# Bilinear field-pair interactions and a three-layer MLP over gathered embeddings

A Trainium2 kernel in raw Bass, and a series of changes to it. Each change is traced through the code, then its result is given.

The kernel processes four tiles of 512 samples, and Pool, PE and ACT walk one static list, `EVENTS`, while DVE and SP loop over the tiles. Pool gathers embedding rows, PE transposes each pair of fields into `x_ps`, and ACT copies the result to `e_t` and, rearranged, to `quad_t`. For each of 128 units per tile PE multiplies pair weights by embeddings into `main_ps`, and DVE multiplies the result by the partner embeddings into `prod`. Pool folds most rounds of four units by accumulating DMA, PE reduces them with selector matmuls into `z_ps`, and ACT moves each group of eight rounds to `z_sb`, to which SP adds the context rows for the MLP. All order between engines comes from counting semaphores such as `evicted`, `mains`, `products`, `dma_folded`, `reduced` and `z_out`.

## The inputs

The reference program's inputs, by name, type and shape:

~~~text
dense_ctx: float32 [2048, 16]
ids: int32 [2048, 32]
tbl_0: float32 [125000, 64]
tbl_1: float32 [1000, 64]
tbl_2: float32 [1000, 64]
tbl_3: float32 [1000, 64]
tbl_4: float32 [12500, 64]
tbl_5: float32 [1250, 64]
tbl_6: float32 [12500, 64]
tbl_7: float32 [1250, 64]
tbl_8: float32 [1250, 64]
tbl_9: float32 [1000, 64]
tbl_10: float32 [1000, 64]
tbl_11: float32 [125000, 64]
tbl_12: float32 [12500, 64]
tbl_13: float32 [125000, 64]
tbl_14: float32 [12500, 64]
tbl_15: float32 [1000, 64]
tbl_16: float32 [1000, 64]
tbl_17: float32 [12500, 64]
tbl_18: float32 [12500, 64]
tbl_19: float32 [12500, 64]
tbl_20: float32 [1250, 64]
tbl_21: float32 [12500, 64]
tbl_22: float32 [1000, 64]
tbl_23: float32 [1000, 64]
tbl_24: float32 [1250, 64]
tbl_25: float32 [1000, 64]
tbl_26: float32 [1000, 64]
tbl_27: float32 [1000, 64]
tbl_28: float32 [1250, 64]
tbl_29: float32 [1250, 64]
tbl_30: float32 [1250, 64]
tbl_31: float32 [1000, 64]
W_top1: float32 [512, 512]
b_top1: float32 [512]
W_top2: float32 [512, 256]
b_top2: float32 [256]
W_top3: float32 [256, 1]
L0_rec_w: float32 [496, 64, 64]
~~~

## The kernel

This version passes the check below.

~~~python
from contextlib import ExitStack
import concourse.bass as bass
from concourse import mybir
BATCH, FIELDS, EMBED, CTX = 2048, 32, 64, 16
HID1, HID2 = 512, 256
P = 128
TILE = 512
TILES = BATCH // TILE
SUBS = TILE // P
DUOS, QUADS = FIELDS // 2, FIELDS // 4
HALF, BLOCK = EMBED // 2, 32
PAIRS = FIELDS * (FIELDS - 1) // 2
KTILES = 4
MLP_STEPS = HID1 // P + HID2 // P + 1
GATHERS = 16 * 2 * SUBS
def pair_index(i, j):
    return i * (FIELDS - 1) - i * (i - 1) // 2 + j - i - 1
def order_pieces():
    pieces = []
    for m in range(DUOS - 1, 1, -1):
        if m % 2 == 0:
            pieces.append(("duo", m, m + 1))
        pieces += [("low", m, q) for q in range(QUADS - 1, m // 2, -1)]
    pieces.insert(len(pieces) - 2, ("duo", 0, 1))
    return pieces + [("low", m, q) for q in range(QUADS - 1, 0, -1) for m in (1, 0)]
SECOND = {"duo": "twin", "low": "high"}
PIECES = order_pieces()
ROUND = 4
ROUNDS = 2 * len(PIECES) // ROUND
UNITS = []
for _r in range(ROUNDS):
    _two = PIECES[2 * _r:2 * _r + 2]
    UNITS += _two + [(SECOND[_k], _a, _b) for _k, _a, _b in _two]
NUNIT = len(UNITS)
def duos_of(u):
    kind, m, q = UNITS[u]
    return (m, q) if kind in ("duo", "twin") else (m, 2 * q, 2 * q + 1)
def moved_of(u):
    kind, m, q = UNITS[u]
    return (m, q) if kind in ("duo", "twin") else (m,)
FIRST_OF_DUO = [min(u for u in range(NUNIT) if m in duos_of(u)) for m in range(DUOS)]
FINAL_OF_DUO = [max(u for u in range(NUNIT) if m in moved_of(u)) for m in range(DUOS)]
FINAL_OF_QUAD = [max((u for u, (k, _, q) in enumerate(UNITS) if k == "high" and q == Q), default=-1) for Q in range(QUADS)]
ROUNDS_KT = ROUNDS // KTILES
W_PARTS = [(a, min(a + 16, NUNIT)) for a in (0, 1, 3, 6, 10, 15, 21)] + [(a, a + 20) for a in (28, 48, 68, 88, 108)]
W_PARTS = [(a, b) for (a, _), (b, _) in zip(W_PARTS, W_PARTS[1:] + [(NUNIT, 0)])]
MAIN = 3
P_SLOTS = 12
PAST = 2
LAG = 4
E_SLOTS = 6
Q_SLOTS = 8
G_SLOTS = 6
FULL = [r for r in range(ROUNDS) if all(PIECES[2 * r + h][0] == "low" for h in range(2))]
DMA_FOLDS = FULL
DVE_FOLDS = []
POOL_GATHERS = 4
def z_row(u, x, n):
    r, p = divmod(u, ROUND)
    kt, rr = divmod(r, ROUNDS_KT)
    return kt * P + 32 * (2 * (p % 2) + x) + 4 * rr + n + (2 if UNITS[u][0] == "twin" else 0)
def w1_rows():
    rows, ctx = [0] * (KTILES * P), 0
    for u, (kind, m, q) in enumerate(UNITS):
        for x in range(2):
            for n in range(4 if kind in ("low", "high") else 2):
                if kind == "twin" and n == x:
                    rows[z_row(u, x, n)] = PAIRS + ctx
                    ctx += 1
                elif kind == "twin":
                    k = q if x == 0 else m
                    rows[z_row(u, x, n)] = pair_index(2 * k, 2 * k + 1)
                else:
                    rows[z_row(u, x, n)] = pair_index(2 * m + x, 2 * q + n if kind == "duo" else 4 * q + n)
    return rows
W1_ROWS = w1_rows()
CTX_ROWS = [[(z % P, W1_ROWS[z] - PAIRS) for z in range(kt * P, kt * P + P) if W1_ROWS[z] >= PAIRS] for kt in range(KTILES)]
DUO_ROUNDS = (-8, -6, -4, -2, 0, 2, 4, 6, 8, 10, 12, 14, 16, 18, 20, 22)
MLP_ROUNDS = (3, 5, 7, 9, 11, 13, 15)
def order_events():
    due = {}
    for t in range(TILES):
        for j, r in enumerate(DUO_ROUNDS):
            m = DUOS - 1 - j
            at = t * NUNIT + ROUND * r if t else min(FIRST_OF_DUO[m] - (j > 6), ROUND * (r + 1) if j > 12 else NUNIT)
            due.setdefault(at, []).append(("duo", t, m))
        if t:
            for n, r in enumerate(MLP_ROUNDS):
                due.setdefault(t * NUNIT + ROUND * r, []).append(("mlp", t - 1, n))
    ev = []
    for t in range(TILES):
        for u in range(NUNIT):
            ev += due.get(t * NUNIT + u, [])
            ev.append(("unit", t, u))
            if u % ROUND == LAG - 1:
                r = t * ROUNDS + u // ROUND - PAST
                if r >= 0:
                    ev.append(("reduce", r // ROUNDS, r % ROUNDS))
                    if r % ROUNDS_KT == ROUNDS_KT - 1:
                        ev.append(("z", r // ROUNDS, r % ROUNDS // ROUNDS_KT))
    ev += [("reduce", TILES - 1, ROUNDS - k) for k in range(PAST, 0, -1)] + [("z", TILES - 1, KTILES - 1)]
    return ev + [("mlp", TILES - 1, n) for n in range(MLP_STEPS)]
EVENTS = order_events()
EVICTED = {}
for _e in EVENTS:
    if _e[0] in ("duo", "mlp"):
        EVICTED[_e] = len(EVICTED) + 1
def dlrm_tower(nc, const, ids, wsrc, w1, w2, w3, b1, b2, ctx_t, tables, out):
    F32, I32 = mybir.dt.float32, mybir.dt.int32
    ALU, ACT = mybir.AluOpType, mybir.ActivationFunctionType
    LOW, UP = slice(0, EMBED), slice(EMBED, P)
    with ExitStack() as stack:
        def sb(name, shape, dt=F32):
            return stack.enter_context(nc.sbuf_tensor(name, shape, dt))
        def sem(name):
            return stack.enter_context(nc.semaphore(name))
        const_sb = sb("const_sb", [P, const.shape[1]])
        ident = const_sb[:, 0:P]
        sel_duo = const_sb[:, P:P + 62]
        sel_quad = const_sb[:, P + 62:P + 122]
        idx = sb("idx", [P, TILES, FIELDS * SUBS], I32)
        emb = sb("emb", [P, G_SLOTS, SUBS, P])
        e_t = sb("e_t", [P, E_SLOTS, TILE])
        quad_t = sb("quad_t", [P, Q_SLOTS, 2, TILE])
        w_sb = sb("w_sb", [P, NUNIT, P])
        prod = sb("prod", [P, 2 * P_SLOTS, TILE])
        y_sb = sb("y_sb", [1, TILE])
        z_sb = sb("z_sb", [P, KTILES, TILE])
        h1 = sb("h1", [P, HID1 // P, TILE])
        h2 = sb("h2", [P, HID2 // P, TILE])
        w1_sb = sb("w1_sb", [P, KTILES, HID1])
        w2_sb = sb("w2_sb", [P, HID1 // P, HID2])
        w3_sb = sb("w3_sb", [P, HID2 // P])
        b1_sb = sb("b1_sb", [P, HID1 // P])
        b2_sb = sb("b2_sb", [P, HID2 // P])
        main_ps = stack.enter_context(nc.psum_tensor("main_ps", [P, 2 * MAIN, TILE], F32))
        z_ps = stack.enter_context(nc.psum_tensor("z_ps", [P, TILE], F32))
        x_ps = stack.enter_context(nc.psum_tensor("x_ps", [P, TILE], F32))
        const_in = sem("const_in")
        mlp_in = sem("mlp_in")
        ctx_in = sem("ctx_in")
        idx_in = [sem("idx_first"), sem("idx_rest")]
        w_in = [sem(f"w_in{k}") for k in range(len(W_PARTS))]
        gathered = [sem(f"gathered{s}") for s in range(G_SLOTS)]
        transposed = sem("transposed")
        evicted = sem("evicted")
        mains = sem("mains")
        products = sem("products")
        folded = sem("folded")
        dma_folded = [sem(f"dma_folded{k}") for k in range(3)]
        reduced = sem("reduced")
        z_out = sem("z_out")
        mlp_ps = sem("mlp_ps")
        y_out = sem("y_out")
        block = stack.enter_context(nc.Block())
        def duo_number(t, m):
            return DUOS * t + DUOS - 1 - m
        def e_duo(t, m, n=1):
            s = duo_number(t, m) % E_SLOTS
            return e_t[:, s:s + n, :]
        def quad_slot(t, q):
            return ((QUADS - 1) * t + QUADS - 1 - q) % Q_SLOTS
        def mlp_bank(t, n):
            return main_ps[:, n, :] if t == TILES - 1 and n < 2 * MAIN else x_ps[:, :]
        @block.gpsimd
        def _(pool):
            pool.wait_ge(idx_in[0], 16)
            pool.nop(nofuse=True)
            def gather(n, k):
                t, m = n // DUOS, DUOS - 1 - n % DUOS
                if n == DUOS and k == 0:
                    pool.wait_ge(idx_in[1], 16)
                    pool.nop(nofuse=True)
                if n >= G_SLOTS and k == 0:
                    pool.wait_ge(transposed, n - G_SLOTS + 1)
                    pool.nop(nofuse=True)
                odd, s = divmod(k, SUBS)
                f = 2 * m + odd
                pool.indirect_dma_start(
                    out=emb[:, n % G_SLOTS, s, odd * EMBED:(odd + 1) * EMBED], out_offset=None,
                    in_=tables[f], in_offset=bass.IndirectOffsetOnAxis(
                        ap=idx[:, t, f * SUBS + s:f * SUBS + s + 1], axis=0),
                ).then_inc(gathered[n % G_SLOTS], 16)
            def fold(t, r):
                n = len(DMA_FOLDS) * t + DMA_FOLDS.index(r)
                s = 2 * ((NUNIT * t + ROUND * r) % P_SLOTS)
                pool.wait_ge(products, NUNIT * t + ROUND * (r + 1))
                pool.nop(nofuse=True)
                pool.dma_start(prod[:, s:s + 4, :].rearrange("p a n -> p (a n)"), prod[:, s + 4:s + 8, :].rearrange("p a n -> p (a n)"),
                               accum_op=ALU.add).then_inc(dma_folded[n % 3], 16)
            todo = [(n, k) for n in range(TILES * DUOS) for k in range(2 * SUBS)]
            seen = G_SLOTS
            for kind, t, n in EVENTS:
                if kind == "duo":
                    seen = duo_number(t, n) + 1 + G_SLOTS
                elif kind == "unit" and n % ROUND == ROUND - 1:
                    room = len([g for g in todo if g[0] < seen])
                    for _ in range(min(room, POOL_GATHERS if t or n > 10 * ROUND else room)):
                        gather(*todo.pop(0))
                    if n // ROUND in DMA_FOLDS:
                        fold(t, n // ROUND)
            for s in range(G_SLOTS):
                pool.wait_ge(gathered[s], GATHERS * (TILES * DUOS // G_SLOTS))
        @block.sync
        def _(sp):
            sp.dma_start(idx[:, 0, :], ids[:, 0, :]).then_inc(idx_in[0], 16)
            sp.dma_start(const_sb[:, :], const).then_inc(const_in, 16)
            for k, (a, b) in enumerate(W_PARTS):
                sp.dma_start(w_sb[:, a:b, :], wsrc[:, a:b, :]).then_inc(w_in[k], 16)
                if k == 6:
                    sp.dma_start(idx[:, 1:, :], ids[:, 1:, :]).then_inc(idx_in[1], 16)
            for dst, src in ((w1_sb, w1), (w2_sb, w2)):
                sp.dma_start(dst[:, :, :], src).then_inc(mlp_in, 16)
            for dst, src in ((w3_sb, w3), (b1_sb, b1), (b2_sb, b2)):
                sp.dma_start(dst[:, :], src).then_inc(mlp_in, 16)
            for t in range(TILES):
                for kt in range(KTILES):
                    if CTX_ROWS[kt]:
                        sp.wait_ge(z_out, KTILES * t + kt + 1)
                    for row, f in CTX_ROWS[kt]:
                        sp.dma_start(z_sb[row:row + 1, kt, :], ctx_t[f:f + 1, t * TILE:(t + 1) * TILE]).then_inc(ctx_in, 16)
                if t > 0:
                    sp.wait_ge(evicted, EVICTED["mlp", t - 1, MLP_STEPS - 1])
                    sp.dma_start(out[:, (t - 1) * TILE:t * TILE], y_sb[:, :]).then_inc(y_out, 16)
            sp.wait_ge(evicted, EVICTED["mlp", TILES - 1, MLP_STEPS - 1])
            sp.dma_start(out[:, (TILES - 1) * TILE:], y_sb[:, :]).then_inc(y_out, 16)
            sp.wait_ge(y_out, 16 * TILES)
        @block.tensor
        def _(pe):
            def transpose_duo(t, m):
                n = duo_number(t, m)
                pe.wait_ge(gathered[n % G_SLOTS], GATHERS * (n // G_SLOTS + 1))
                before = EVICTED["duo", t, m] - 1
                if before:
                    pe.wait_ge(evicted, before)
                for s in range(SUBS):
                    last = nc.tensor.transpose(x_ps[:, s * P:(s + 1) * P], emb[:, n % G_SLOTS, s, :], ident)
                last.then_inc(transposed, 1)
            def main_products(t, u):
                kind, m, q = UNITS[u]
                for d in range(DUOS):
                    if FIRST_OF_DUO[d] == u:
                        pe.wait_ge(evicted, EVICTED["duo", t, d])
                for k, (a, _) in enumerate(W_PARTS):
                    if t == 0 and u == a:
                        pe.wait_ge(w_in[k], 16)
                done = NUNIT * t + u - MAIN + 1
                if done > 0:
                    pe.wait_ge(products, done)
                slot = 2 * ((NUNIT * t + u) % MAIN)
                even, odd = (e_duo(t, m + 1), e_duo(t, m)) if kind == "twin" else (e_duo(t, m), e_duo(t, m))
                nc.tensor.matmul(main_ps[:, slot, :], w_sb[LOW, u, :], even[LOW, 0, :], start=True, stop=True)
                nc.tensor.matmul(main_ps[:, slot + 1, :], w_sb[UP, u, :], odd[UP, 0, :], start=True, stop=True)\
                  .then_inc(mains, 1)
            def reduce_round(t, r):
                kt = r // ROUNDS_KT
                if r % ROUNDS_KT == 0 and KTILES * t + kt > 0:
                    pe.wait_ge(z_out, KTILES * t + kt)
                pe.wait_ge(products, NUNIT * t + ROUND * (r + 1))
                if r in DVE_FOLDS:
                    pe.wait_ge(folded, len(DVE_FOLDS) * t + DVE_FOLDS.index(r) + 1)
                if r in DMA_FOLDS:
                    n = len(DMA_FOLDS) * t + DMA_FOLDS.index(r)
                    pe.wait_ge(dma_folded[n % 3], 16 * (n // 3 + 1))
                rr = r % ROUNDS_KT
                for p in range(2 if r in DVE_FOLDS or r in DMA_FOLDS else ROUND):
                    kind, slot = UNITS[ROUND * r + p][0], 2 * ((NUNIT * t + ROUND * r + p) % P_SLOTS)
                    for x in range(2):
                        g = 2 * (p % 2) + x
                        if kind in ("low", "high"):
                            lhs = sel_quad[:, 28 - 4 * rr:60 - 4 * rr]
                        else:
                            s = 2 * rr + (kind == "twin")
                            lhs = sel_duo[:, 30 - 2 * s:62 - 2 * s]
                        last = nc.tensor.matmul(z_ps[32 * g:32 * g + 32, :], lhs, prod[:, slot + x, :], start=(rr == 0 and p < 2),
                                                stop=(rr == ROUNDS_KT - 1 and p >= 2 - 2 * (r in DVE_FOLDS or r in DMA_FOLDS)))
                last.then_inc(reduced, 1)
            def mlp(t, n):
                bank = mlp_bank(t, n)
                if t == 0 and n == 0:
                    pe.wait_ge(mlp_in, 5 * 16)
                if n == 0:
                    pe.wait_ge(ctx_in, 16 * CTX * (t + 1))
                pe.wait_ge(evicted, EVICTED["mlp", t, 0] - 1 if t == TILES - 1 and n else EVICTED["mlp", t, n] - 1)
                if t == TILES - 1:
                    pe.wait_ge(products, NUNIT * TILES)
                if n < HID1 // P:
                    w, x, m = w1_sb, z_sb, n
                elif n < MLP_STEPS - 1:
                    w, x, m = w2_sb, h1, n - HID1 // P
                else:
                    w, x, m = w3_sb, h2, 0
                depth = HID2 // P if x is h2 else KTILES
                for k in range(depth):
                    if n == 0 and k in (0, KTILES - 1):
                        pe.wait_ge(z_out, KTILES * (t + 1) - (k == 0))
                    if n == HID1 // P:
                        pe.wait_ge(evicted, EVICTED["mlp", t, k])
                    if x is h2:
                        pe.wait_ge(evicted, EVICTED["mlp", t, HID1 // P + k])
                        lhs, dst = w3_sb[:, k:k + 1], bank[0:1, :]
                    else:
                        lhs, dst = w[:, k, m * P:(m + 1) * P], bank[:, :]
                    last = nc.tensor.matmul(dst, lhs, x[:, k, :], start=(k == 0), stop=(k == depth - 1))
                last.then_inc(mlp_ps, 1)
            pe.wait_ge(const_in, 16)
            for kind, t, n in EVENTS:
                if kind == "duo":
                    transpose_duo(t, n)
                elif kind == "unit":
                    main_products(t, n)
                elif kind == "reduce":
                    reduce_round(t, n)
                elif kind == "mlp":
                    mlp(t, n)
        @block.vector
        def _(dve):
            for t in range(TILES):
                for u, (kind, m, q) in enumerate(UNITS):
                    n = NUNIT * t + u
                    dve.wait_ge(mains, n + 1)
                    if n >= P_SLOTS:
                        dve.wait_ge(reduced, (n - P_SLOTS) // ROUND + 1)
                    if kind == "twin":
                        e_q = e_duo(t, q, 2)
                    elif kind == "duo":
                        e_q = e_duo(t, q).to_broadcast([P, 2, TILE])
                    else:
                        h = int(kind == "high")
                        e_q = quad_t[:, quad_slot(t, q), h:h + 1, :].to_broadcast([P, 2, TILE])
                    slot, s = 2 * (n % MAIN), 2 * (n % P_SLOTS)
                    nc.vector.tensor_tensor(prod[:, s:s + 2, :], main_ps[:, slot:slot + 2, :], e_q, ALU.mult)\
                      .then_inc(products, 1)
                    if u % ROUND == 1 and n >= ROUND and (u // ROUND - 1) % ROUNDS in DVE_FOLDS:
                        dve.wait_ge(products, n - 1)
                        s = 2 * ((n - ROUND - 1) % P_SLOTS)
                        low, high = prod[:, s:s + ROUND, :], prod[:, s + ROUND:s + 2 * ROUND, :]
                        nc.vector.tensor_tensor(low, low, high, ALU.add).then_inc(folded, 1)
            if ROUNDS - 1 in DVE_FOLDS:
                dve.wait_ge(products, NUNIT * TILES)
                s = 2 * ((NUNIT * TILES - ROUND) % P_SLOTS)
                low, high = prod[:, s:s + ROUND, :], prod[:, s + ROUND:s + 2 * ROUND, :]
                nc.vector.tensor_tensor(low, low, high, ALU.add).then_inc(folded, 1)
        @block.scalar
        def _(act):
            def keep_duo(t, m):
                act.wait_ge(transposed, duo_number(t, m) + 1)
                past = duo_number(t, m) - E_SLOTS
                if past >= 0:
                    act.wait_ge(products, NUNIT * (past // DUOS) + FINAL_OF_DUO[DUOS - 1 - past % DUOS] + 1)
                q = m // 2
                if q > 0:
                    gone, r = divmod((QUADS - 1) * t + QUADS - 1 - q - Q_SLOTS, QUADS - 1)
                    if gone >= 0 and m % 2:
                        act.wait_ge(products, NUNIT * gone + FINAL_OF_QUAD[QUADS - 1 - r] + 1)
                    for h in range(2):
                        for x in range(2):
                            rows, to = EMBED * x + HALF * h, EMBED * (m % 2) + BLOCK * x
                            nc.scalar.activation(quad_t[to:to + BLOCK, quad_slot(t, q), h, :], x_ps[rows:rows + HALF, :], ACT.Copy)
                nc.scalar.activation(e_duo(t, m)[:, 0, :], x_ps[:, :], ACT.Copy).then_inc(evicted, 1)
            def z_tile(t, kt):
                act.wait_ge(reduced, ROUNDS * t + ROUNDS_KT * (kt + 1))
                if kt == 0 and t > 0:
                    act.wait_ge(mlp_ps, MLP_STEPS * (t - 1) + HID1 // P)
                nc.scalar.activation(z_sb[:, kt, :], z_ps[:, :], ACT.Copy).then_inc(z_out, 1)
            def mlp(t, n):
                if t == 0 and n == 0:
                    act.wait_ge(mlp_in, 5 * 16)
                act.wait_ge(mlp_ps, MLP_STEPS * t + n + 1)
                bank = mlp_bank(t, n)
                if n < HID1 // P:
                    ins = nc.scalar.activation(h1[:, n, :], bank[:, :], ACT.Relu, bias=b1_sb[:, n:n + 1])
                elif n < MLP_STEPS - 1:
                    m = n - HID1 // P
                    ins = nc.scalar.activation(h2[:, m, :], bank[:, :], ACT.Relu, bias=b2_sb[:, m:m + 1])
                else:
                    if t > 0:
                        act.wait_ge(y_out, 16 * t)
                    ins = nc.scalar.activation(y_sb[:, :], bank[0:1, :], ACT.Copy)
                ins.then_inc(evicted, 1)
            for kind, t, n in EVENTS:
                if kind == "duo":
                    keep_duo(t, n)
                elif kind == "z":
                    z_tile(t, n)
                elif kind == "mlp":
                    mlp(t, n)
def kernel(**inputs):
    import numpy as np
    import concourse.bacc as bacc
    from concourse.bass_utils import run_bass_kernel_spmd
    nc = bacc.Bacc("TRN2", target_bir_lowering=False, num_devices=1)
    a = {k: np.asarray(v) for k, v in inputs.items()}
    const = np.zeros((P, P + 122), np.float32)
    const[:, :P] = np.eye(P, dtype=np.float32)
    const[:EMBED, P + 30] = 1
    const[EMBED:, P + 31] = 1
    for n in range(4):
        const[BLOCK * n:BLOCK * n + BLOCK, P + 62 + 28 + n] = 1
    pair = a["L0_rec_w"]
    w = np.zeros((P, NUNIT, P), np.float32)
    for u, (kind, m, q) in enumerate(UNITS):
        for x in range(2):
            rows = slice(EMBED * x, EMBED * x + EMBED)
            if kind == "duo":
                for n in range(2):
                    w[rows, u, EMBED * n:EMBED * n + EMBED] = pair[pair_index(2 * m + x, 2 * q + n)]
            elif kind == "twin":
                if x == 0:
                    w[rows, u, EMBED:] = pair[pair_index(2 * q, 2 * q + 1)]
                else:
                    w[rows, u, :EMBED] = pair[pair_index(2 * m, 2 * m + 1)].T
            else:
                h = HALF * (kind == "high")
                for n in range(4):
                    w[rows, u, BLOCK * n:BLOCK * n + BLOCK] = pair[pair_index(2 * m + x, 4 * q + n)][:, h:h + HALF]
    arrays = {
        "const": const,
        "ids": a["ids"].reshape(TILES, SUBS, P, FIELDS).transpose(2, 0, 3, 1).reshape(P, TILES, FIELDS * SUBS),
        "w": w,
        "w1": a["W_top1"][W1_ROWS].reshape(KTILES, P, HID1).transpose(1, 0, 2),
        "w2": a["W_top2"].reshape(HID1 // P, P, HID2).transpose(1, 0, 2),
        "w3": a["W_top3"].reshape(HID2 // P, P).T,
        "b1": a["b_top1"].reshape(HID1 // P, P).T,
        "b2": a["b_top2"].reshape(HID2 // P, P).T,
        "ctx": a["dense_ctx"].T,
    }
    for f in range(FIELDS):
        arrays[f"tbl_{f}"] = a[f"tbl_{f}"]
    arrays = {f"in_{k}": np.ascontiguousarray(v) for k, v in arrays.items()}
    ap = {k: nc.dram_tensor(k, v.shape, mybir.dt.from_np(v.dtype), kind="ExternalInput").ap()
          for k, v in arrays.items()}
    out = nc.dram_tensor("out_y", (1, BATCH), mybir.dt.float32, kind="ExternalOutput").ap()
    dlrm_tower(nc, ap["in_const"], ap["in_ids"], ap["in_w"], ap["in_w1"], ap["in_w2"], ap["in_w3"], ap["in_b1"],
               ap["in_b2"], ap["in_ctx"], [ap[f"in_tbl_{f}"] for f in range(FIELDS)], out)
    r = run_bass_kernel_spmd(nc, [arrays], core_ids=[0])
    return r.results[0]["out_y"].reshape(BATCH, 1)
~~~

## The check

Each version is built for the chip and then run in the instruction-level simulator with its race detector on. The run must end, and the outputs must be finite and agree with the reference within bounds. A version can fail by a data race (a PSUM bank conflict among them), a semaphore race, a deadlock, NaN or inf, wrong values, a read of memory that it has not written, or a refusal by the build. The simulator fills memory that was never written with NaN and refuses most reads of bytes that still belong to an earlier tile.

## Change 1, to the kernel above

~~~diff
--- before.py
+++ after.py
@@ -42,11 +42,11 @@
 FINAL_OF_DUO = [max(u for u in range(NUNIT) if m in moved_of(u)) for m in range(DUOS)]
 FINAL_OF_QUAD = [max((u for u, (k, _, q) in enumerate(UNITS) if k == "high" and q == Q), default=-1) for Q in range(QUADS)]
 ROUNDS_KT = ROUNDS // KTILES
-W_PARTS = [(a, min(a + 16, NUNIT)) for a in (0, 1, 3, 6, 10, 15, 21)] + [(a, a + 20) for a in (28, 48, 68, 88, 108)]
-W_PARTS = [(a, b) for (a, _), (b, _) in zip(W_PARTS, W_PARTS[1:] + [(NUNIT, 0)])]
+W_SLOTS, W_PART = 64, 8
+W_PARTS = W_SLOTS // W_PART
 MAIN = 3
-P_SLOTS = 12
-PAST = 2
+P_SLOTS = 16
+PAST = 3
 LAG = 4
 E_SLOTS = 6
 Q_SLOTS = 8
@@ -122,7 +122,7 @@
         emb = sb("emb", [P, G_SLOTS, SUBS, P])
         e_t = sb("e_t", [P, E_SLOTS, TILE])
         quad_t = sb("quad_t", [P, Q_SLOTS, 2, TILE])
-        w_sb = sb("w_sb", [P, NUNIT, P])
+        w_sb = sb("w_sb", [P, W_SLOTS, P])
         prod = sb("prod", [P, 2 * P_SLOTS, TILE])
         y_sb = sb("y_sb", [1, TILE])
         z_sb = sb("z_sb", [P, KTILES, TILE])
@@ -140,7 +140,7 @@
         mlp_in = sem("mlp_in")
         ctx_in = sem("ctx_in")
         idx_in = [sem("idx_first"), sem("idx_rest")]
-        w_in = [sem(f"w_in{k}") for k in range(len(W_PARTS))]
+        w_in = [sem(f"w_in{k}") for k in range(W_PARTS)]
         gathered = [sem(f"gathered{s}") for s in range(G_SLOTS)]
         transposed = sem("transposed")
         evicted = sem("evicted")
@@ -205,25 +205,29 @@
         def _(sp):
             sp.dma_start(idx[:, 0, :], ids[:, 0, :]).then_inc(idx_in[0], 16)
             sp.dma_start(const_sb[:, :], const).then_inc(const_in, 16)
-            for k, (a, b) in enumerate(W_PARTS):
-                sp.dma_start(w_sb[:, a:b, :], wsrc[:, a:b, :]).then_inc(w_in[k], 16)
-                if k == 6:
-                    sp.dma_start(idx[:, 1:, :], ids[:, 1:, :]).then_inc(idx_in[1], 16)
+            def load_weights(n):
+                if n >= W_PARTS:
+                    sp.wait_ge(mains, W_PART * (n - W_PARTS + 1))
+                a, s = W_PART * n % NUNIT, W_PART * (n % W_PARTS)
+                sp.dma_start(w_sb[:, s:s + W_PART, :], wsrc[:, a:a + W_PART, :]).then_inc(w_in[n % W_PARTS], 16)
+            for n in range(W_PARTS):
+                load_weights(n)
+            sp.dma_start(idx[:, 1:, :], ids[:, 1:, :]).then_inc(idx_in[1], 16)
             for dst, src in ((w1_sb, w1), (w2_sb, w2)):
                 sp.dma_start(dst[:, :, :], src).then_inc(mlp_in, 16)
             for dst, src in ((w3_sb, w3), (b1_sb, b1), (b2_sb, b2)):
                 sp.dma_start(dst[:, :], src).then_inc(mlp_in, 16)
-            for t in range(TILES):
-                for kt in range(KTILES):
-                    if CTX_ROWS[kt]:
-                        sp.wait_ge(z_out, KTILES * t + kt + 1)
-                    for row, f in CTX_ROWS[kt]:
-                        sp.dma_start(z_sb[row:row + 1, kt, :], ctx_t[f:f + 1, t * TILE:(t + 1) * TILE]).then_inc(ctx_in, 16)
-                if t > 0:
-                    sp.wait_ge(evicted, EVICTED["mlp", t - 1, MLP_STEPS - 1])
-                    sp.dma_start(out[:, (t - 1) * TILE:t * TILE], y_sb[:, :]).then_inc(y_out, 16)
-            sp.wait_ge(evicted, EVICTED["mlp", TILES - 1, MLP_STEPS - 1])
-            sp.dma_start(out[:, (TILES - 1) * TILE:], y_sb[:, :]).then_inc(y_out, 16)
+            for kind, t, n in EVENTS:
+                if kind == "unit" and n % W_PART == W_PART - 1 and NUNIT * t + n + W_SLOTS < NUNIT * TILES:
+                    load_weights((NUNIT * t + n) // W_PART + W_PARTS)
+                elif kind == "z":
+                    if CTX_ROWS[n]:
+                        sp.wait_ge(z_out, KTILES * t + n + 1)
+                    for row, f in CTX_ROWS[n]:
+                        sp.dma_start(z_sb[row:row + 1, n, :], ctx_t[f:f + 1, t * TILE:(t + 1) * TILE]).then_inc(ctx_in, 16)
+                elif kind == "mlp" and n == MLP_STEPS - 1:
+                    sp.wait_ge(evicted, EVICTED["mlp", t, n])
+                    sp.dma_start(out[:, t * TILE:(t + 1) * TILE], y_sb[:, :]).then_inc(y_out, 16)
             sp.wait_ge(y_out, 16 * TILES)
         @block.tensor
         def _(pe):
@@ -241,16 +245,16 @@
                 for d in range(DUOS):
                     if FIRST_OF_DUO[d] == u:
                         pe.wait_ge(evicted, EVICTED["duo", t, d])
-                for k, (a, _) in enumerate(W_PARTS):
-                    if t == 0 and u == a:
-                        pe.wait_ge(w_in[k], 16)
+                if u % W_PART == 0:
+                    n = (NUNIT * t + u) // W_PART
+                    pe.wait_ge(w_in[n % W_PARTS], 16 * (n // W_PARTS + 1))
                 done = NUNIT * t + u - MAIN + 1
                 if done > 0:
                     pe.wait_ge(products, done)
                 slot = 2 * ((NUNIT * t + u) % MAIN)
                 even, odd = (e_duo(t, m + 1), e_duo(t, m)) if kind == "twin" else (e_duo(t, m), e_duo(t, m))
-                nc.tensor.matmul(main_ps[:, slot, :], w_sb[LOW, u, :], even[LOW, 0, :], start=True, stop=True)
-                nc.tensor.matmul(main_ps[:, slot + 1, :], w_sb[UP, u, :], odd[UP, 0, :], start=True, stop=True)\
+                nc.tensor.matmul(main_ps[:, slot, :], w_sb[LOW, u % W_SLOTS, :], even[LOW, 0, :], start=True, stop=True)
+                nc.tensor.matmul(main_ps[:, slot + 1, :], w_sb[UP, u % W_SLOTS, :], odd[UP, 0, :], start=True, stop=True)\
                   .then_inc(mains, 1)
             def reduce_round(t, r):
                 kt = r // ROUNDS_KT
~~~

The change turns `w_sb` into a ring of 64 slots that `load_weights` refills in parts of eight, moves the SP queue onto `EVENTS`, and raises `P_SLOTS` to 16 and `PAST` to 3. Two things are to be checked: whether each `w_sb` part is overwritten only after the matmuls that read it, and whether each `dma_folded` semaphore has at most one unconfirmed fold in flight.

`load_weights(n)` for n of 8 and above waits for `mains` at 8 * (n - 7), then overwrites the slots of part n - 8. A unit increments `mains` on its second matmul, and TensorE matmuls complete in program order, so both halves of every unit of that part have been read. No part is overwritten early.

Fold n increments `dma_folded[n % 3]`. `FULL` begins 2, 4, 5, 7, 8, 9, 11, 12, 13, 14, so folds 6 and 9 of tile 0 are rounds 11 and 14 and share `dma_folded[0]`. Pool waits for `products` at 60 before fold 9. With `P_SLOTS` at 16 those products needed `reduced` only at 11, rounds 0 to 10. With `PAST` at 3 PE reduces round 11 after unit 59, and Pool's `transposed` waits name only transposes before unit 59.

Fold 9 can therefore start while PE's wait for fold 6, at 48, is pending. The Trainium skill's page "DMA: Bandwidth & Descriptors" says that a later DMA's increments can fill an earlier one's count. The wait can pass before fold 6 has landed: a semaphore race.

Verdict: it fails with a semaphore race.

Result: the version failed with a semaphore race.

~~~text
SemaphoreRace: Pool (I-529) increments semaphore 124:dma_folded0 from 48 to 64 and is not ordered after PE (I-2571)'s wait for it >= 48, which can be met by Pool (I-478) (incremented it to 48) and also by this update: on hardware the wait may pass after either.
~~~

## Change 2, to the kernel above

~~~diff
--- before.py
+++ after.py
@@ -40,6 +40,7 @@
     return (m, q) if kind in ("duo", "twin") else (m,)
 FIRST_OF_DUO = [min(u for u in range(NUNIT) if m in duos_of(u)) for m in range(DUOS)]
 FINAL_OF_DUO = [max(u for u in range(NUNIT) if m in moved_of(u)) for m in range(DUOS)]
+FIRST_OF_QUAD = [min((u for u, (k, _, q) in enumerate(UNITS) if k == "low" and q == Q), default=-1) for Q in range(QUADS)]
 FINAL_OF_QUAD = [max((u for u, (k, _, q) in enumerate(UNITS) if k == "high" and q == Q), default=-1) for Q in range(QUADS)]
 ROUNDS_KT = ROUNDS // KTILES
 W_PARTS = [(a, min(a + 16, NUNIT)) for a in (0, 1, 3, 6, 10, 15, 21)] + [(a, a + 20) for a in (28, 48, 68, 88, 108)]
@@ -48,7 +49,7 @@
 P_SLOTS = 12
 PAST = 2
 LAG = 4
-E_SLOTS = 6
+E_SLOTS = 8
 Q_SLOTS = 8
 G_SLOTS = 6
 FULL = [r for r in range(ROUNDS) if all(PIECES[2 * r + h][0] == "low" for h in range(2))]
@@ -75,8 +76,8 @@
     return rows
 W1_ROWS = w1_rows()
 CTX_ROWS = [[(z % P, W1_ROWS[z] - PAIRS) for z in range(kt * P, kt * P + P) if W1_ROWS[z] >= PAIRS] for kt in range(KTILES)]
-DUO_ROUNDS = (-8, -6, -4, -2, 0, 2, 4, 6, 8, 10, 12, 14, 16, 18, 20, 22)
-MLP_ROUNDS = (3, 5, 7, 9, 11, 13, 15)
+DUO_ROUNDS = (-9, -7, -5, -3, -1, 1, 3, 5, 7, 9, 11, 13, 15, 17, 19, 21)
+MLP_ROUNDS = (4, 6, 8, 10, 12, 14, 16)
 def order_events():
     due = {}
     for t in range(TILES):
@@ -124,10 +125,10 @@
         quad_t = sb("quad_t", [P, Q_SLOTS, 2, TILE])
         w_sb = sb("w_sb", [P, NUNIT, P])
         prod = sb("prod", [P, 2 * P_SLOTS, TILE])
-        y_sb = sb("y_sb", [1, TILE])
         z_sb = sb("z_sb", [P, KTILES, TILE])
         h1 = sb("h1", [P, HID1 // P, TILE])
         h2 = sb("h2", [P, HID2 // P, TILE])
+        y_sb = h1[0:1, 0, :]
         w1_sb = sb("w1_sb", [P, KTILES, HID1])
         w2_sb = sb("w2_sb", [P, HID1 // P, HID2])
         w3_sb = sb("w3_sb", [P, HID2 // P])
@@ -143,6 +144,7 @@
         w_in = [sem(f"w_in{k}") for k in range(len(W_PARTS))]
         gathered = [sem(f"gathered{s}") for s in range(G_SLOTS)]
         transposed = sem("transposed")
+        kept = sem("kept")
         evicted = sem("evicted")
         mains = sem("mains")
         products = sem("products")
@@ -221,9 +223,9 @@
                         sp.dma_start(z_sb[row:row + 1, kt, :], ctx_t[f:f + 1, t * TILE:(t + 1) * TILE]).then_inc(ctx_in, 16)
                 if t > 0:
                     sp.wait_ge(evicted, EVICTED["mlp", t - 1, MLP_STEPS - 1])
-                    sp.dma_start(out[:, (t - 1) * TILE:t * TILE], y_sb[:, :]).then_inc(y_out, 16)
+                    sp.dma_start(out[:, (t - 1) * TILE:t * TILE], y_sb).then_inc(y_out, 16)
             sp.wait_ge(evicted, EVICTED["mlp", TILES - 1, MLP_STEPS - 1])
-            sp.dma_start(out[:, (TILES - 1) * TILE:], y_sb[:, :]).then_inc(y_out, 16)
+            sp.dma_start(out[:, (TILES - 1) * TILE:], y_sb).then_inc(y_out, 16)
             sp.wait_ge(y_out, 16 * TILES)
         @block.tensor
         def _(pe):
@@ -240,7 +242,10 @@
                 kind, m, q = UNITS[u]
                 for d in range(DUOS):
                     if FIRST_OF_DUO[d] == u:
-                        pe.wait_ge(evicted, EVICTED["duo", t, d])
+                        if d > 1:
+                            pe.wait_ge(kept, (DUOS - 2) * t + DUOS - d)
+                        else:
+                            pe.wait_ge(evicted, EVICTED["duo", t, d])
                 for k, (a, _) in enumerate(W_PARTS):
                     if t == 0 and u == a:
                         pe.wait_ge(w_in[k], 16)
@@ -327,6 +332,8 @@
                         e_q = e_duo(t, q).to_broadcast([P, 2, TILE])
                     else:
                         h = int(kind == "high")
+                        if FIRST_OF_QUAD[q] == u:
+                            dve.wait_ge(evicted, EVICTED["duo", t, 2 * q])
                         e_q = quad_t[:, quad_slot(t, q), h:h + 1, :].to_broadcast([P, 2, TILE])
                     slot, s = 2 * (n % MAIN), 2 * (n % P_SLOTS)
                     nc.vector.tensor_tensor(prod[:, s:s + 2, :], main_ps[:, slot:slot + 2, :], e_q, ALU.mult)\
@@ -348,16 +355,18 @@
                 past = duo_number(t, m) - E_SLOTS
                 if past >= 0:
                     act.wait_ge(products, NUNIT * (past // DUOS) + FINAL_OF_DUO[DUOS - 1 - past % DUOS] + 1)
+                last = nc.scalar.activation(e_duo(t, m)[:, 0, :], x_ps[:, :], ACT.Copy)
                 q = m // 2
                 if q > 0:
+                    last.then_inc(kept, 1)
                     gone, r = divmod((QUADS - 1) * t + QUADS - 1 - q - Q_SLOTS, QUADS - 1)
                     if gone >= 0 and m % 2:
                         act.wait_ge(products, NUNIT * gone + FINAL_OF_QUAD[QUADS - 1 - r] + 1)
                     for h in range(2):
                         for x in range(2):
                             rows, to = EMBED * x + HALF * h, EMBED * (m % 2) + BLOCK * x
-                            nc.scalar.activation(quad_t[to:to + BLOCK, quad_slot(t, q), h, :], x_ps[rows:rows + HALF, :], ACT.Copy)
-                nc.scalar.activation(e_duo(t, m)[:, 0, :], x_ps[:, :], ACT.Copy).then_inc(evicted, 1)
+                            last = nc.scalar.activation(quad_t[to:to + BLOCK, quad_slot(t, q), h, :], x_ps[rows:rows + HALF, :], ACT.Copy)
+                last.then_inc(evicted, 1)
             def z_tile(t, kt):
                 act.wait_ge(reduced, ROUNDS * t + ROUNDS_KT * (kt + 1))
                 if kt == 0 and t > 0:
@@ -368,15 +377,15 @@
                     act.wait_ge(mlp_in, 5 * 16)
                 act.wait_ge(mlp_ps, MLP_STEPS * t + n + 1)
                 bank = mlp_bank(t, n)
+                if n == 0 and t > 0:
+                    act.wait_ge(y_out, 16 * t)
                 if n < HID1 // P:
                     ins = nc.scalar.activation(h1[:, n, :], bank[:, :], ACT.Relu, bias=b1_sb[:, n:n + 1])
                 elif n < MLP_STEPS - 1:
                     m = n - HID1 // P
                     ins = nc.scalar.activation(h2[:, m, :], bank[:, :], ACT.Relu, bias=b2_sb[:, m:m + 1])
                 else:
-                    if t > 0:
-                        act.wait_ge(y_out, 16 * t)
-                    ins = nc.scalar.activation(y_sb[:, :], bank[0:1, :], ACT.Copy)
+                    ins = nc.scalar.activation(y_sb, bank[0:1, :], ACT.Copy)
                 ins.then_inc(evicted, 1)
             for kind, t, n in EVENTS:
                 if kind == "duo":
~~~

The change copies `e_duo` before the quads and signals it with `kept`, raises `E_SLOTS` to 8, shifts duo and MLP rounds, and places `y_sb` in `h1`. Two things are to be checked: whether every DVE read of `quad_t` follows the copies that fill it, and whether row 0 of `h1` is free whenever `y_sb` or the next tile's first layer is written.

DVE reads `quad_t` only in low and high units. `FIRST_OF_QUAD[q]` is the first low unit of quad q (1 for quad 7, 124 for quad 1), and there DVE waits for `EVICTED["duo", t, 2 * q]`. Duo 2q is kept after duo 2q + 1, and its `evicted` increment sits on its fourth quad copy. ACT's queue is strict FIFO, so that count covers all eight copies into the slot. Before a slot is refilled, ACT waits for the products of `FINAL_OF_QUAD`. Every read lies between its own fill and the next one.

PE reads `h1[:, 0, :]` in MLP steps 4 and 5. ACT writes `y_sb` after `mlp_ps` reaches 7 * t + 7, which PE's step 6 signals, and matmuls complete in order. Step 0 of tile t waits for `y_out` at 16 * t before it writes `h1`. SP's store for tile t - 1 needs `z_out` at 4 * t + 3 and that tile's step 6, events of rounds 25 and 16 of tile t. Both precede step 0 of tile t in `EVENTS`, so row 0 is free and this wait closes no circle. Step 3 of tile t - 1 now stands after ACT's first z event of tile t, which waits for it, but PE's step 3 needs only evictions that stand before that event.

Verdict: it passes the check.

Result: the version passed the check.

## Change 3, on top of change 2

~~~diff
--- before.py
+++ after.py
@@ -242,10 +242,7 @@
                 kind, m, q = UNITS[u]
                 for d in range(DUOS):
                     if FIRST_OF_DUO[d] == u:
-                        if d > 1:
-                            pe.wait_ge(kept, (DUOS - 2) * t + DUOS - d)
-                        else:
-                            pe.wait_ge(evicted, EVICTED["duo", t, d])
+                        pe.wait_ge(evicted, EVICTED["duo", t, d])
                 for k, (a, _) in enumerate(W_PARTS):
                     if t == 0 and u == a:
                         pe.wait_ge(w_in[k], 16)
~~~

The change makes `main_products` wait on `evicted` for every duo, so that no engine waits on `kept` any more. Two things are to be checked: whether the awaited `evicted` count implies that the earlier `e_duo` copy has landed, and whether ACT can reach that count without products that the waiting PE has yet to make possible.

In `keep_duo` the first ACT instruction copies `x_ps` to `e_duo`. For duos 15 to 2 four quad copies follow, and the last of them increments `evicted`; for duos 1 and 0 the `e_duo` copy itself does. The Trainium skill's page "PSUM — Partial Sum Buffer" says that ScalarE's queue is strict FIFO and that an engine-attached increment fires on completion. `EVICTED["duo", t, d]` therefore implies a landed `e_t` slot.

ACT has two products waits ahead of that increment. With eight `e_t` slots, the duos of a later tile placed before units 92, 100, 108, 116 and 124 of the previous tile wait for its units 42, 50, 62, 71 and 86. Those before units 4, 12 and 20 of their own tile wait for the previous tile's units 99, 126 and 127; the rest wait for units up to 31. The closest quad wait is duo 13's, for unit 103, before unit 108. All these units stand earlier in PE's order than the transpose, which itself precedes `FIRST_OF_DUO`. PE's wait blocks nothing that ACT needs.

Verdict: it passes the check.

Result: the version passed the check.

## Change 4, to the kernel above

This one passes the check and is taken as given; a later change starts from it.

~~~diff
--- before.py
+++ after.py
@@ -147,7 +147,7 @@
         mains = sem("mains")
         products = sem("products")
         folded = sem("folded")
-        dma_folded = [sem(f"dma_folded{k}") for k in range(3)]
+        dma_folded = [sem(f"dma_folded{k}") for k in range(4)]
         reduced = sem("reduced")
         z_out = sem("z_out")
         mlp_ps = sem("mlp_ps")
~~~

## Change 5, on top of change 2

~~~diff
--- before.py
+++ after.py
@@ -76,8 +76,8 @@
     return rows
 W1_ROWS = w1_rows()
 CTX_ROWS = [[(z % P, W1_ROWS[z] - PAIRS) for z in range(kt * P, kt * P + P) if W1_ROWS[z] >= PAIRS] for kt in range(KTILES)]
-DUO_ROUNDS = (-9, -7, -5, -3, -1, 1, 3, 5, 7, 9, 11, 13, 15, 17, 19, 21)
-MLP_ROUNDS = (4, 6, 8, 10, 12, 14, 16)
+DUO_ROUNDS = (-8, -6, -4, -2, 0, 2, 4, 6, 8, 10, 12, 14, 16, 18, 20, 22)
+MLP_ROUNDS = (3, 5, 7, 9, 11, 13, 15)
 def order_events():
     due = {}
     for t in range(TILES):
@@ -125,6 +125,7 @@
         quad_t = sb("quad_t", [P, Q_SLOTS, 2, TILE])
         w_sb = sb("w_sb", [P, NUNIT, P])
         prod = sb("prod", [P, 2 * P_SLOTS, TILE])
+        y_sb = sb("y_sb", [1, TILE])
         z_sb = sb("z_sb", [P, KTILES, TILE])
         h1 = sb("h1", [P, HID1 // P, TILE])
         h2 = sb("h2", [P, HID2 // P, TILE])
~~~

The change restores the earlier `DUO_ROUNDS` and `MLP_ROUNDS` and adds a `y_sb` tensor ahead of `z_sb`, while the later line `y_sb = h1[0:1, 0, :]` stays. Two things are to be checked: whether the restored rounds let PE and ACT advance without waiting on each other in a cycle, and whether all SBUF tensors together fit in a partition with `E_SLOTS` at 8.

With `E_SLOTS` at 8 and the restored rounds, the duos placed before units 96, 104, 112 and 120 of the previous tile wait for its units 42, 50, 62 and 71. Those before units 0, 8, 16 and 24 of their own tile wait for the previous tile's units 86, 99, 126 and 127, and the rest for units up to 31. PE has issued each of these units earlier, so PE and ACT form no circle.

`y_sb = sb("y_sb", [1, TILE])` reserves 2,048 bytes in every partition, although it uses one row. The later `y_sb = h1[0:1, 0, :]` rebinds only the Python name; the tensor stays on `stack`. The bytes per partition, in allocation order, are 1,000, 2,048, 12,288, 16,384 for `e_t`, 32,768, 65,536, 49,152, 2,048 for `y_sb`, 8,192, 8,192, 4,096 and 8,192 for `w1_sb`, together 209,896.

The Trainium skill's page "SBUF — State Buffer" gives 224 KiB less 16 KiB of descriptor scratch, which is 212,992 bytes. At most 3,096 remain, and `w2_sb` needs 4 * 256 * 4 = 4,096. The allocation of `w2_sb` cannot be made.

Verdict: the build refuses it.

Result: the version was refused by the build.

~~~text
AssertionError: ran out of SBUF while allocating tensor w2_sb (dt.float32[128, 4, 256]); need 4096B, have 2912B (base=226432, top=229344)
  line 444, in kernel: dlrm_tower(nc, ap["in_const"], ap["in_ids"], ap["in_w"], ap["in_w1"], ap["in_w2"], ap["in_w3"], ap["in_b1"],
  line 134, in dlrm_tower: w2_sb = sb("w2_sb", [P, HID1 // P, HID2])
  line 115, in sb: return stack.enter_context(nc.sbuf_tensor(name, shape, dt))
~~~

## Change 6, on top of change 4

~~~diff
--- before.py
+++ after.py
@@ -42,11 +42,11 @@
 FINAL_OF_DUO = [max(u for u in range(NUNIT) if m in moved_of(u)) for m in range(DUOS)]
 FINAL_OF_QUAD = [max((u for u, (k, _, q) in enumerate(UNITS) if k == "high" and q == Q), default=-1) for Q in range(QUADS)]
 ROUNDS_KT = ROUNDS // KTILES
-W_PARTS = [(a, min(a + 16, NUNIT)) for a in (0, 1, 3, 6, 10, 15, 21)] + [(a, a + 20) for a in (28, 48, 68, 88, 108)]
-W_PARTS = [(a, b) for (a, _), (b, _) in zip(W_PARTS, W_PARTS[1:] + [(NUNIT, 0)])]
+W_SLOTS, W_PART = 64, 8
+W_PARTS = W_SLOTS // W_PART
 MAIN = 3
-P_SLOTS = 12
-PAST = 2
+P_SLOTS = 16
+PAST = 3
 LAG = 4
 E_SLOTS = 6
 Q_SLOTS = 8
@@ -122,7 +122,7 @@
         emb = sb("emb", [P, G_SLOTS, SUBS, P])
         e_t = sb("e_t", [P, E_SLOTS, TILE])
         quad_t = sb("quad_t", [P, Q_SLOTS, 2, TILE])
-        w_sb = sb("w_sb", [P, NUNIT, P])
+        w_sb = sb("w_sb", [P, W_SLOTS, P])
         prod = sb("prod", [P, 2 * P_SLOTS, TILE])
         y_sb = sb("y_sb", [1, TILE])
         z_sb = sb("z_sb", [P, KTILES, TILE])
@@ -140,7 +140,7 @@
         mlp_in = sem("mlp_in")
         ctx_in = sem("ctx_in")
         idx_in = [sem("idx_first"), sem("idx_rest")]
-        w_in = [sem(f"w_in{k}") for k in range(len(W_PARTS))]
+        w_in = [sem(f"w_in{k}") for k in range(W_PARTS)]
         gathered = [sem(f"gathered{s}") for s in range(G_SLOTS)]
         transposed = sem("transposed")
         evicted = sem("evicted")
@@ -187,7 +187,7 @@
                 pool.wait_ge(products, NUNIT * t + ROUND * (r + 1))
                 pool.nop(nofuse=True)
                 pool.dma_start(prod[:, s:s + 4, :].rearrange("p a n -> p (a n)"), prod[:, s + 4:s + 8, :].rearrange("p a n -> p (a n)"),
-                               accum_op=ALU.add).then_inc(dma_folded[n % 3], 16)
+                               accum_op=ALU.add).then_inc(dma_folded[n % 4], 16)
             todo = [(n, k) for n in range(TILES * DUOS) for k in range(2 * SUBS)]
             seen = G_SLOTS
             for kind, t, n in EVENTS:
@@ -205,25 +205,29 @@
         def _(sp):
             sp.dma_start(idx[:, 0, :], ids[:, 0, :]).then_inc(idx_in[0], 16)
             sp.dma_start(const_sb[:, :], const).then_inc(const_in, 16)
-            for k, (a, b) in enumerate(W_PARTS):
-                sp.dma_start(w_sb[:, a:b, :], wsrc[:, a:b, :]).then_inc(w_in[k], 16)
-                if k == 6:
-                    sp.dma_start(idx[:, 1:, :], ids[:, 1:, :]).then_inc(idx_in[1], 16)
+            def load_weights(n):
+                if n >= W_PARTS:
+                    sp.wait_ge(mains, W_PART * (n - W_PARTS + 1))
+                a, s = W_PART * n % NUNIT, W_PART * (n % W_PARTS)
+                sp.dma_start(w_sb[:, s:s + W_PART, :], wsrc[:, a:a + W_PART, :]).then_inc(w_in[n % W_PARTS], 16)
+            for n in range(W_PARTS):
+                load_weights(n)
+            sp.dma_start(idx[:, 1:, :], ids[:, 1:, :]).then_inc(idx_in[1], 16)
             for dst, src in ((w1_sb, w1), (w2_sb, w2)):
                 sp.dma_start(dst[:, :, :], src).then_inc(mlp_in, 16)
             for dst, src in ((w3_sb, w3), (b1_sb, b1), (b2_sb, b2)):
                 sp.dma_start(dst[:, :], src).then_inc(mlp_in, 16)
-            for t in range(TILES):
-                for kt in range(KTILES):
-                    if CTX_ROWS[kt]:
-                        sp.wait_ge(z_out, KTILES * t + kt + 1)
-                    for row, f in CTX_ROWS[kt]:
-                        sp.dma_start(z_sb[row:row + 1, kt, :], ctx_t[f:f + 1, t * TILE:(t + 1) * TILE]).then_inc(ctx_in, 16)
-                if t > 0:
-                    sp.wait_ge(evicted, EVICTED["mlp", t - 1, MLP_STEPS - 1])
-                    sp.dma_start(out[:, (t - 1) * TILE:t * TILE], y_sb[:, :]).then_inc(y_out, 16)
-            sp.wait_ge(evicted, EVICTED["mlp", TILES - 1, MLP_STEPS - 1])
-            sp.dma_start(out[:, (TILES - 1) * TILE:], y_sb[:, :]).then_inc(y_out, 16)
+            for kind, t, n in EVENTS:
+                if kind == "unit" and n % W_PART == W_PART - 1 and NUNIT * t + n + W_SLOTS < NUNIT * TILES:
+                    load_weights((NUNIT * t + n) // W_PART + W_PARTS)
+                elif kind == "z":
+                    if CTX_ROWS[n]:
+                        sp.wait_ge(z_out, KTILES * t + n + 1)
+                    for row, f in CTX_ROWS[n]:
+                        sp.dma_start(z_sb[row:row + 1, n, :], ctx_t[f:f + 1, t * TILE:(t + 1) * TILE]).then_inc(ctx_in, 16)
+                elif kind == "mlp" and n == MLP_STEPS - 1:
+                    sp.wait_ge(evicted, EVICTED["mlp", t, n])
+                    sp.dma_start(out[:, t * TILE:(t + 1) * TILE], y_sb[:, :]).then_inc(y_out, 16)
             sp.wait_ge(y_out, 16 * TILES)
         @block.tensor
         def _(pe):
@@ -241,16 +245,16 @@
                 for d in range(DUOS):
                     if FIRST_OF_DUO[d] == u:
                         pe.wait_ge(evicted, EVICTED["duo", t, d])
-                for k, (a, _) in enumerate(W_PARTS):
-                    if t == 0 and u == a:
-                        pe.wait_ge(w_in[k], 16)
+                if u % W_PART == 0:
+                    n = (NUNIT * t + u) // W_PART
+                    pe.wait_ge(w_in[n % W_PARTS], 16 * (n // W_PARTS + 1))
                 done = NUNIT * t + u - MAIN + 1
                 if done > 0:
                     pe.wait_ge(products, done)
                 slot = 2 * ((NUNIT * t + u) % MAIN)
                 even, odd = (e_duo(t, m + 1), e_duo(t, m)) if kind == "twin" else (e_duo(t, m), e_duo(t, m))
-                nc.tensor.matmul(main_ps[:, slot, :], w_sb[LOW, u, :], even[LOW, 0, :], start=True, stop=True)
-                nc.tensor.matmul(main_ps[:, slot + 1, :], w_sb[UP, u, :], odd[UP, 0, :], start=True, stop=True)\
+                nc.tensor.matmul(main_ps[:, slot, :], w_sb[LOW, u % W_SLOTS, :], even[LOW, 0, :], start=True, stop=True)
+                nc.tensor.matmul(main_ps[:, slot + 1, :], w_sb[UP, u % W_SLOTS, :], odd[UP, 0, :], start=True, stop=True)\
                   .then_inc(mains, 1)
             def reduce_round(t, r):
                 kt = r // ROUNDS_KT
@@ -261,7 +265,7 @@
                     pe.wait_ge(folded, len(DVE_FOLDS) * t + DVE_FOLDS.index(r) + 1)
                 if r in DMA_FOLDS:
                     n = len(DMA_FOLDS) * t + DMA_FOLDS.index(r)
-                    pe.wait_ge(dma_folded[n % 3], 16 * (n // 3 + 1))
+                    pe.wait_ge(dma_folded[n % 4], 16 * (n // 4 + 1))
                 rr = r % ROUNDS_KT
                 for p in range(2 if r in DVE_FOLDS or r in DMA_FOLDS else ROUND):
                     kind, slot = UNITS[ROUND * r + p][0], 2 * ((NUNIT * t + ROUND * r + p) % P_SLOTS)
~~~

The change turns `w_sb` into a ring of 64 slots refilled by `load_weights`, moves the SP queue onto `EVENTS`, raises `P_SLOTS` to 16 and `PAST` to 3, and indexes `dma_folded` modulo four. Two things are to be checked: whether each `dma_folded` semaphore has at most one unconfirmed fold in flight, and whether SP's in-order waits never withhold weights that PE needs to satisfy them.

Fold n increments `dma_folded[n % 4]`, and each round has at most one fold, so fold n - 4 lies at least four rounds back. Pool issues the fold of round R after all of R's `products`. DVE's products of round R wait for `reduced` at R - 3, rounds 0 to R - 4, because `P_SLOTS` is 16. PE's `reduce_round` waits on the fold's semaphore before the matmul that increments `reduced`. PE has thus confirmed fold n - 4 before fold n starts, and each semaphore has at most one unconfirmed fold.

SP now walks `EVENTS`. After unit 8k + 7 it waits for `mains` at 8 * (k + 1) and loads part k + 8, so the parts loaded run through unit 8k + 71. Its other waits in this walk are for `z_out` at a z event and for `evicted` at MLP step 6, and these rest on events at or before that place. Context rows are loaded by round 26 of tile t, and step 0 needs them in round 3 of tile t + 1 or after the last z event. PE can meet every SP wait with weights already requested, so nothing deadlocks.

Verdict: it passes the check.

Result: the version passed the check.
